# A change to a kernel

A Trainium2 kernel in raw Bass. Each change is traced through the code before it is run; then its result is given, and at the end why.

## The inputs

From the reference program:

~~~python
kernel_name = 'mk_metaformer_d2_conv_nchw512_r4_33ca97'
~~~

The reference program's inputs, by name, type and shape:

~~~text
x: float32 [16, 128, 32, 32]
L0_conv_se_w1: float32 [8, 128]
L0_conv_se_b1: float32 [8]
L0_conv_se_w2: float32 [128, 8]
L0_conv_se_b2: float32 [128]
L0_conv_down_w: float32 [128, 256]
L0_conv_gus: float32 [1024, 32, 32]
L0_ffn_Wg: float32 [128, 8]
L0_ffn_W1: float32 [8, 128, 384]
L0_ffn_W2: float32 [8, 384, 128]
L0_ffn_W3: float32 [8, 128, 384]
L0_ffn_b3: float32 [8, 384]
L1_conv_codebook: float32 [1024]
L1_conv_bias: float32 [128]
L1_ffn_gate_w: float32 [8, 128]
L1_ffn_w1: float32 [8, 128, 512]
L1_ffn_b1: float32 [8, 512]
L1_ffn_w2: float32 [8, 512, 128]
L1_ffn_b2: float32 [8, 128]
~~~

## The kernel

This version passes the check below. Parts that the changes do not touch are left out, as marked.

~~~python
from contextlib import ExitStack
import concourse.bass as bass
from concourse import mybir
F32 = mybir.dt.float32
I32 = mybir.dt.int32
U32 = mybir.dt.uint32
ALU = mybir.AluOpType
ACT = mybir.ActivationFunctionType
AX_X = mybir.AxisListType.X
P = 128
class Order:
    def __init__(self, eng, sem, visit, per, before=0):
        self.eng, self.sem, self.base, self.per, self.k = eng, sem, before + visit * per, per, 0
    def step(self, ins):
        ins.then_inc(self.sem, 1)
        self.k += 1
    def settle(self):
        self.eng.wait_ge(self.sem, self.base + self.k)
    def link(self, ins):
        self.step(ins)
        self.settle()
    def end(self):
        assert self.k == self.per, (self.sem, self.k, self.per)
RSQRT_LINKS = 10
def rsqrt(v, order, x, y_int, tmp, out_ins, begin=True, end=True):
    y = y_int.bitcast(F32)
    if begin:
        order.link(v.tensor_scalar(y_int, x.bitcast(I32), 1, None, ALU.arith_shift_right))
        order.link(v.tensor_scalar(y_int, y_int, -1, 0x5F3759DF, ALU.mult, ALU.add))
    for n in range(0 if begin else 1, 3 if end else 1):
        order.link(v.scalar_tensor_tensor(out=tmp, in0=y, scalar=-0.5, in1=y, op0=ALU.mult, op1=ALU.mult))
        order.link(v.tensor_tensor(tmp, tmp, x, ALU.mult))
        if n < 2:
            order.link(v.scalar_tensor_tensor(out=y, in0=tmp, scalar=1.5, in1=y, op0=ALU.add, op1=ALU.mult))
    return out_ins(tmp, y) if end else None
class Arena:
    def __init__(self, tensor, words):
        self.tensor, self.words, self.at = tensor, words, 0
    def take(self, *shape, parts=P):
        n = 1
        for s in shape:
            n *= s
        ap = self.tensor[0:parts, self.at:self.at + n]
        self.at += n
        assert self.at <= self.words, ("SBUF is full", self.at, self.words)
        if len(shape) == 2:
            ap = ap.rearrange("p (a b) -> p a b", a=shape[0])
        elif len(shape) == 3:
            ap = ap.rearrange("p (a b c) -> p a b c", a=shape[0], b=shape[1])
        return ap
def repeat(eng, first, last, body):
    body(first)
    with eng.Fori(first + 1, last) as turn:
        body(turn)
STAT_LINKS = 7
def token_stats(v, order, st, mean, var, tmp, eps, n):
    even, odd, even2, odd2 = (st[:, 0:n, c] for c in (1, 4, 2, 5))
    order.step(v.tensor_tensor(mean, even, odd, ALU.add))
    order.step(v.tensor_tensor(tmp, even, odd, ALU.subtract))
    order.link(v.tensor_tensor(var, even2, odd2, ALU.add))
    order.step(v.tensor_scalar(mean, mean, 0.5, None, ALU.mult))
    order.link(v.tensor_tensor(tmp, tmp, tmp, ALU.mult))
    order.link(v.scalar_tensor_tensor(out=var, in0=tmp, scalar=P / 4, in1=var, op0=ALU.mult, op1=ALU.add))
    order.link(v.tensor_scalar(var, var, 1.0 / P, eps, ALU.mult, ALU.add))
B, C, HW = 16, 128, 1024
IMG = 32
NBLK = B * HW // P
KB = HW // P
PAIRS = B // 2
E8 = 8
# ... lines 71 to 77 stand in the diff
PT = RING // 2
PAIR = 2 * P
KC = KB // 2
G_VISITS = (3, 3, 2)
GROUPS = len(G_VISITS)
G_BLOCKS = tuple(2 * KB * n for n in G_VISITS)
G_FIRST = tuple(sum(G_BLOCKS[:g]) for g in range(GROUPS))
G_PAIRS = tuple(-(-(n + E8 - 1) // PT) * PT for n in G_BLOCKS)
P_FIRST = tuple(sum(G_PAIRS[:g]) for g in range(GROUPS))
# ... lines 87 to 100 stand in the diff
ROW_W = P + 6
ID, RSTD, SHIFT, SLOT0, W0, DW = range(P, ROW_W)
NOWHERE = 1 << 20
# ... lines 104 to 109 stand in the diff
KER = 7
CODES = 1024
CG = 8
NCG = C // CG
EDGE = KER // 2
DX = 2 * IMG - 1
# ... lines 116 to 118 left out
def metaformer(nc, x, se_w1, se_b1, se_w2, se_b2, down_w, gus, moe_wg, moe_w1, moe_w2, moe_w3, moe_b3,
               codebook, conv_bias, gate_w, ffn_w1, ffn_b1, ffn_w2, ffn_b2, out):
    hid = se_w1.shape[0]
    with ExitStack() as ctx:
        sems = {}
        def sem(name):
            if name not in sems:
                sems[name] = ctx.enter_context(nc.semaphore(name))
            return sems[name]
        WORDS = 53200
        arena = Arena(ctx.enter_context(nc.sbuf_tensor("arena", [P, WORDS], F32)), WORDS)
        tp = [ctx.enter_context(nc.psum_tensor(f"tp{i}", [P, 1024], F32)) for i in range(2)]
        zp = [ctx.enter_context(nc.psum_tensor(f"zp{i}", [P, 512], F32)) for i in range(2)]
        gp = [ctx.enter_context(nc.psum_tensor(f"gp{i}", [P, 512], F32)) for i in range(2)]
        rows = arena.take(NBLK, ROW_W)
        xt = rows[:, :, 0:P]
# ... lines 135 to 145 left out
        gate_sum = arena.take(E8)
# ... lines 147 to 155 left out
        slot = arena.take(2, NBLK)
        weight = arena.take(2, NBLK)
        row_id = arena.take(NBLK)
# ... lines 159 to 167 stand in the diff
        mask = arena.take(6, IMG)
        npad = arena.take(KB)
        w1t_se = arena.take(hid)
# ... lines 171 to 176 left out
        xs = [arena.take(2, KB, XS_W) for _ in range(2)]
# ... lines 178 to 193 left out
        arena.at = phase
        arena.at = phase + NBLK * P
        w13 = arena.take(PT, 2, F0)
        tiles_in = arena.take(RING, ROW_W)
        act_h = [arena.take(FC0, PAIR) for _ in range(2)]
        tok_t = [arena.take(PAIR) for _ in range(2)]
# ... lines 200 to 202 left out
        tok_n = [arena.take(2, P) for _ in range(2)]
        second = arena.take(RING)
# ... lines 205 to 211 stand in the diff
        rsi_c = arena.take(2 * KB)
# ... lines 213 to 225 stand in the diff
        fb1 = [arena.take(FC1) for _ in range(2)]
        fb2 = [arena.take(P) for _ in range(2)]
        quad_in = [arena.take(QT, ROW_W) for _ in range(CT // QT)]
        quad_n = [arena.take(QT, P) for _ in range(2)]
        quad_second = arena.take(CT // QT, QT)
        quad_at = arena.take(CT // QT, QT)
        quad_t = [arena.take(QT * P) for _ in range(2)]
        hid_t = [arena.take(FC1, QT * P) for _ in range(2)]
        y_quad = [arena.take(QT, P) for _ in range(2)]
# ... lines 235 to 245 stand in the diff
        results = scratch("results", 2 * TOKENS, P)
        codes = scratch("codes", CODES + P)
        taps = scratch("taps", IMG, C, KER, IMG)
        code_idx = e_hot[:, 0, 0, :]
        code_val = e_hot[:, 0, 1, :]
        tap_w, tap_sign = (e_tmp[0:KER * KER, n].rearrange("p k e -> p (k e)")[:, 0:P] for n in range(2))
        early = rows.rearrange("p k w -> p (k w)")
# ... lines 253 to 260 left out
        banks = [tp[0][:, 0:512], tp[0][:, 512:1024], tp[1][:, 0:512], tp[1][:, 512:1024],
# ... lines 262 to 267 left out
        def pipeline(eng, visit, route=None, aside=None):
# ... lines 269 to 279 left out
        def _(sp):
            ld = lambda dst, src: sp.dma_start(dst, src, allow_slow_non_contiguous=True).then_inc(sem("const_in"), 16)
# ... lines 282 to 290 left out
            def aside(n):
                if n == 0:
# ... lines 293 to 298 left out
                    for row in range(KER * KER):
                        at = code_place(KER - 1 - row // KER, KER - 1 - row % KER)
# ... lines 301 to 306 left out
            part = G_PAIRS[1] // 2
# ... lines 308 to 310 left out
            def visit(i, s, front, mid, back):
                if front and not (isinstance(i, int) and i == PAIRS - 1):
                    sp.wait_ge(sem("f1_done"), 2 * i + 2)
                    sp.dma_start(xc, x[bass.ds(2 * i + 2, 2)].rearrange("b c p -> c b p")).then_inc(sem("x_in"), 16)
# ... lines 315 to 331 left out
            sp.wait_ge(sem("lg_ready"), PAIRS)
# ... lines 333 to 335 left out
            def all_sent(stages):
                for j in range(SENDS_AHEAD):
                    sp.wait_ge(sem(f"sent{j}"), 16 * SENT[stages - 1] // SENDS_AHEAD)
# ... lines 339 to 348 left out
            def load_results(dst, name, n, u):
                blocks = dst[u].shape[1]
                sp.dma_start(dst[u].rearrange("p k s c -> p k (s c)"), by_token[:, bass.ds(blocks * n, blocks), :]
                             ).then_inc(sem(name), 16)
            def load_toep(g):
# ... lines 354 to 360 stand in the diff
            for T in range(PT):
                load_weights(T)
            all_sent(1)
            for T in range(PT):
                load_pair(T, 0, T)
            for T, g, n in PAIR_LIST[PT:]:
                if g and n == 0:
                    all_sent(g + 1)
# ... lines 369 to 374 left out
                if T - 2 in CHUNK_AT:
                    c = CHUNK_AT[T - 2]
                    if c == 0:
# ... lines 378 to 383 stand in the diff
                        for q in range(RING):
                            sp.wait_ge(sem(f"y_out{q}"), 16 * P_FIRST[g] // PT)
                    load_results([y_in], "y_in0", c, 0)
                    if c < 20:
# ... lines 388 to 404 stand in the diff
                                 (fb1[s], ffn_b1[bass.ds(e, 1)].rearrange("e (c f) -> f (e c)", f=P)),
                                 (fb2[s], ffn_b2[bass.ds(e, 1)].partition_broadcast(P))):
# ... lines 407 to 413 stand in the diff
                    sp.wait_ge(sem(f"yq_out{m}"), 64 * (2 * pair + s))
                    sp.dma_start(quad_in[m], slots[GROUPS][bass.ds((2 * per * pair + per * s + m) * QT * P, QT * P), :]
# ... lines 416 to 418 left out
            with sp.Fori(1, E8 // 2) as pair:
# ... lines 420 to 432 left out
        def _(pool):
            g = nc.gpsimd
            n = [0]
            def link(ins):
                n[0] += 1
                ins.then_inc(sem("pool_own"), 1)
                pool.wait_ge(sem("pool_own"), n[0])
# ... lines 440 to 473 left out
            link(g.memset(npad[P - IMG:P, KB - 1:KB], 2.0))
            link(g.iota(t32[:, 0:1].bitcast(I32), pattern=[[0, 1]], base=0, channel_multiplier=1))
            g.memset(t32[:, 4:5], 0.0).then_inc(sem("pool_const"), 1)
            pool.wait_ge(sem("code_idx"), 1)
            for a in range(CODES // P):
                g.indirect_dma_start(code_val[:, a:a + 1], None, codebook.rearrange("(n a) -> n a", a=1),
                                     bass.IndirectOffsetOnAxis(ap=code_idx[:, a:a + 1].bitcast(U32), axis=0),
                                     bounds_check=CODES - 1, oob_is_err=False).then_inc(sem("codes_in"), 16)
            def alone(name, count):
                pool.wait_ge(sem(name), count)
# ... lines 484 to 491 stand in the diff
                                     rows[:, blk, :], None, bounds_check=slots[m].shape[0] - 1, oob_is_err=False
                                     ).then_inc(sem(f"sent{j % SENDS_AHEAD}"), 16)
            def burst(r, first, blocks):
# ... lines 495 to 501 stand in the diff
            pool.wait_ge(sem("taps_made"), 1)
            pool.wait_ge(sem("slots_ready"), 1)
            for n in range(0, G_BLOCKS[0], BURST):
                burst(0, n, BURST)
            pool.wait_ge(sem("fill_out1"), 16 * 4)
# ... lines 507 to 512 stand in the diff
            assert sum(beside) == len(later)
            done = 0
            for T, grp, n in PAIR_LIST:
                if T < len(beside):
                    for r, blk, k in later[done:done + beside[T]]:
# ... lines 518 to 523 stand in the diff
                for q in (2 * (T % PT), 2 * (T % PT) + 1):
# ... lines 525 to 548 stand in the diff
            with pool.Fori(0, E8 // 2) as pair:
                for n in range(2 * per):
                    m, u = n % per, n % 2
                    alone("yq_ready", 2 * per * pair + n + 1)
                    for q in range(QT):
                        g.indirect_dma_start(results, bass.IndirectOffsetOnAxis(ap=quad_at[:, m, q:q + 1].bitcast(U32), axis=0),
# ... lines 555 to 557 left out
        def _(pe):
# ... lines 559 to 567 left out
            for j in range(8):
                dst = tp[j % 2]
# ... lines 570 to 575 left out
            def visit(i, s, front, mid, back):
                c = 1 - s
                def product(j):
# ... lines 579 to 582 left out
                    dst = zp[j % 2][:, 0:2 * P].rearrange("p (b c) -> p b c", b=2)
# ... lines 584 to 587 left out
                    t.matmul(dst, w2t, g2r[c][:, :, j, :], start=False, stop=True).then_inc(sem("z_done"), 1)
# ... lines 589 to 601 left out
                if back:
                    for b in range(2):
# ... lines 604 to 613 left out
                        if b == 0:
                            pe.wait_ge(sem("g2_ready"), 8 * (i if front else PAIRS))
                            if i in (5, PAIRS):
                                pe.wait_ge(sem("ranks_read"), 1 + (5, PAIRS).index(i))
                            if isinstance(i, int) and i > PAIRS:
                                pe.wait_ge(sem("lg_raw"), i - 2)
                        for k in range(KB):
                            at = 2 * P + E8 * (KB * b + k)
# ... lines 622 to 647 left out
                if front:
# ... lines 649 to 655 left out
                    for b in range(2):
# ... lines 657 to 668 left out
                        for kk in range(4):
# ... lines 670 to 672 left out
                            for k in (2 * kk, 2 * kk + 1):
                                dst = gp[kk % 2][:, 256 * (k % 2):256 * (k % 2) + P + 1]
# ... lines 675 to 686 left out
            def ranks(r):
                pe.wait_ge(sem("picked"), r + 1)
                if r < GROUPS:
                    pe.wait_ge(sem("g2_ready"), (40, 64, 64)[r])
                    pe.wait_ge(sem("lg_ready"), (3, 6, 8)[r])
# ... lines 692 to 698 stand in the diff
                if n == 1:
                    pe.wait_ge(sem("tapw_ready"), 1)
# ... lines 701 to 704 left out
            ranks(2)
            pe.wait_ge(sem("moe_in"), 32)
            pe.wait_ge(sem("ranks_read"), GROUPS)
# ... lines 708 to 744 left out
            for T, g, n in PAIR_LIST:
# ... lines 746 to 749 left out
                    up(T + 1)
                gate(T)
# ... lines 752 to 781 stand in the diff
                for k in range(KB):
                    m = t.transpose(tp[u][:, P * k:P * k + P], xt[:, KB * n + k, :], ident)
                m.then_inc(sem("x3_t_done"), 1)
            def chunk_logits(n, u):
                pe.wait_ge(sem("tnc4_ready"), n + 1)
                if n >= 2:
                    pe.wait_ge(sem("lg4_raw"), n - 1)
                for k in range(KB):
                    m = t.matmul(zp[u][:, E8 * k:E8 * k + P], tnc4[u][:, k, :],
                                 gate_s.rearrange("p (a e) -> p a e", a=1).to_broadcast([P, P // E8, E8]), start=True, stop=True)
                m.then_inc(sem("lg4_done"), 1)
            def router(turn, last=False):
                chunk_up(2 * turn + 1, 1)
                chunk_logits(2 * turn, 0)
# ... lines 796 to 808 stand in the diff
                pe.wait_ge(sem("quad_n_ready"), Q + 1)
                if not first:
# ... lines 811 to 821 left out
            def expert_pair(pair, first, last):
                for n in range(2 * per):
# ... lines 824 to 834 left out
                    if not (first and n == 0):
                        if not (first and n < 3):
                            pe.wait_ge(sem("yq_ready"), Q - 2)
                        quad_down(Q - 1, 1 - u, ((n - 1) // per) % 2)
# ... lines 839 to 845 stand in the diff
                expert_pair(pair, False, False)
            expert_pair(E8 // 2 - 1, False, True)
            pe.wait_ge(sem("yq_ready"), E8 * CT // QT)
            def output(turn):
                for u in range(2):
                    pe.wait_ge(sem("fin_ready"), 2 * turn + u + 1)
                    if not isinstance(turn, int):
# ... lines 853 to 858 left out
        def _(act):
            A = nc.scalar.activation
            def visit(i, s, front, mid, back):
# ... lines 862 to 880 left out
                if back:
                    for b in range(2):
                        act.wait_ge(sem("d1_done"), 2 * (i - 2) + b + 1)
                        if b == 0 and isinstance(i, int) and i == PAIRS + 1:
                            act.wait_ge(sem("taps_out"), 16 * IMG)
# ... lines 886 to 908 left out
                if front:
                    act.wait_ge(sem("se2_done"), i + 1)
                    A(gatey, gp[0][:, 8:10], ACT.Sigmoid, bias=b2_se).then_inc(sem("gate_ready"), 1)
# ... lines 912 to 916 left out
                    for b in range(2):
                        for kk in range(4):
# ... lines 919 to 923 left out
                            src = tp[kk // 2][:, 512 * (kk % 2):512 * (kk % 2) + 512].rearrange("p (a w) -> p a w", a=2)
# ... lines 925 to 930 left out
                if 2 <= i < 6:
                    act.wait_ge(sem("taps_made"), 1)
                    for n in range(IMG // 4):
                        col = IMG // 4 * (i - 2) + n
                        act.dma_start(taps[bass.ds(col, 1)].rearrange("i c y x -> (i c) y x"),
# ... lines 936 to 942 stand in the diff
            pipeline(act, visit, weights)
            def hidden_out(T, u):
                act.wait_ge(sem("h_done"), 2 * T + 1)
                A(act_h[u][:, 0:2, :].rearrange("p c f -> p (c f)"), tp[0][:, 0:2 * PAIR], ACT.Silu
                  ).then_inc(sem("silu_ready"), 1)
                act.wait_ge(sem("h_done"), 2 * T + 2)
                A(act_h[u][:, 2, :], h_ps[2], ACT.Silu).then_inc(sem("silu_ready"), 1)
            def tok_t_out(T, u):
                act.wait_ge(sem("tok_t_done"), T + 1)
                A(tok_t[u], gp[0][:, PAIR * u:PAIR * u + PAIR], ACT.Copy).then_inc(sem("tok_t_ready"), 1)
            def tok_n_out(T):
                p = T % PT
                act.wait_ge(sem(f"tile_in{p}"), 16 * (T // PT + 1))
                for q in range(2):
                    src = tiles_in[:, 2 * p + q, :]
                    last = A(tok_n[T % 2][:, q, :], src[:, 0:P], ACT.Identity, bias=src[:, SHIFT:SHIFT + 1],
                             scale=src[:, RSTD:RSTD + 1])
                last.then_inc(sem("tok_n_ready"), 1)
# ... lines 961 to 968 stand in the diff
            tok_n_out(0)
            tok_n_out(1)
# ... lines 971 to 985 left out
            for n in range(TAIL):
                blk = G_FIRST[2] + KB * n
                normalise(CHUNKS + n + 1, blk, blk + KB, True)
            def chunk_out(n, u):
                act.wait_ge(sem("x3_t_done"), n + 1)
                if not (isinstance(n, int) and n < 2):
                    act.wait_ge(sem("lg4_done"), n - 1)
                A(tnc4[u].rearrange("p a b -> p (a b)"), tp[u][:, :], ACT.Copy).then_inc(sem("tnc4_ready"), 1)
            def logits_out(n, u):
                act.wait_ge(sem("lg4_done"), n + 1)
                A(logits[:, bass.ds(KB * n, KB), :], zp[u][:, 0:KB * E8].rearrange("p (k e) -> p k e", e=E8), ACT.Copy
                  ).then_inc(sem("lg4_raw"), 1)
            def router(turn, last=False):
                chunk_out(2 * turn + 1, 1)
                logits_out(2 * turn, 0)
# ... lines 1001 to 1012 stand in the diff
                A(quad_t[u], gp[0][:, :], ACT.Copy).then_inc(sem("quad_t_ready"), 1)
            def gelu_pair(pair, last):
                for n in range(2 * per):
                    Q, u, s = 2 * per * pair + n, n % 2, n // per
                    for c in range(FC1):
                        act.wait_ge(sem("hq_done"), 4 * Q + c + 1)
                        A(hid_t[u][:, c, :], tp[c // 2][:, 512 * (c % 2):512 * (c % 2) + 512], ACT.Gelu,
# ... lines 1020 to 1026 left out
            def output(turn):
                for u in range(2):
# ... lines 1029 to 1032 left out
                    A(fin_t[u], tp[u][:, 0:512], ACT.Copy).then_inc(sem("fin_t_ready"), 1)
# ... lines 1034 to 1037 left out
            for u in range(2):
                act.wait_ge(sem(f"out_done{u}"), 16 * (NBLK // 8))
        @block.vector
        def _(dve):
            v = nc.vector
            cst = Order(dve, sem("dve_const"), 0, 12)
# ... lines 1044 to 1066 left out
            def visit(i, s, front, mid, back):
                if back:
                    o = Order(dve, sem("dve_zstat"), i - 2, 16)
# ... lines 1070 to 1095 left out
                if front:
# ... lines 1097 to 1100 left out
                    o = Order(dve, sem("dve_front"), i, 2 + STAT_LINKS + RSQRT_LINKS)
# ... lines 1102 to 1114 left out
                if back:
                    o = Order(dve, sem("dve_back"), i - 2, 6 + STAT_LINKS + RSQRT_LINKS)
                    blk = 2 * KB * (i - 2)
                    blks = bass.ds(blk, 2 * KB)
# ... lines 1119 to 1131 left out
                    wide = lambda z: z.to_broadcast([P, 2 * KB, E8])
                    lg = logits[:, blks, :]
# ... lines 1134 to 1137 left out
                    v.tensor_tensor(lg, lg, lg_off, ALU.add).then_inc(sem("lg_ready"), 1)
                    o.end()
                if front:
# ... lines 1141 to 1146 left out
                    for b in range(2):
# ... lines 1148 to 1156 left out
                        o = Order(dve, sem("dve_g2"), 2 * i + b, 8)
                        if b or not (isinstance(i, int) and i == 0):
                            dve.wait_ge(sem("g2_ready"), 4 * (2 * i + b))
                        for kk in range(4):
                            dve.wait_ge(sem("at_done"), 4 * (2 * i + b) + kk + 1)
                            src = gp[kk % 2][:, :].rearrange("p (a w) -> p a w", a=2)
# ... lines 1163 to 1169 left out
            def aside(n):
                if n == 1:
                    o = Order(dve, sem("dve_taps"), 0, 3)
# ... lines 1173 to 1180 left out
                    v.tensor_copy(tap_line[:, :, IMG - 1 - EDGE:IMG + EDGE],
                                  gp[0][:, 0:KER * KER].rearrange("p (y x) -> p y x", y=KER)).then_inc(sem("taps_made"), 1)
# ... lines 1183 to 1189 stand in the diff
                best, second, gap, pick = (top[:, n, 0:blocks] for n in range(4))
# ... lines 1191 to 1197 stand in the diff
                    o.link(v.tensor_reduce(value, src, AX_X, ALU.max))
                    o.link(v.tensor_tensor(work, src, wide(value), ALU.is_equal))
                    o.link(v.tensor_tensor(work, work, per_e(prefer), ALU.mult))
                    o.link(v.tensor_reduce(pick, work, AX_X, ALU.max))
                    o.link(v.tensor_tensor(hot, work, wide(pick), ALU.is_equal))
                first_of(best, lg, hots[0])
                o.link(v.scalar_tensor_tensor(out=both, in0=hots[0], scalar=-3.0e38, in1=lg, op0=ALU.mult, op1=ALU.add))
# ... lines 1205 to 1214 left out
                v.tensor_tensor(place, place, rank, ALU.add).then_inc(sem("ranks_read"), 1)
                dve.wait_ge(sem("ranks_read"), r + 1)
# ... lines 1217 to 1269 left out
            def flags_begin(T, n):
                p, part = T % PT, slice(2 * (T % PT), 2 * (T % PT) + FLAGS)
# ... lines 1272 to 1275 left out
            def flags_end(T):
                N, part = T // 2, slice(2 * (T % PT), 2 * (T % PT) + FLAGS)
                dve.wait_ge(sem("flagged"), N + 1)
                v.tensor_tensor(y_w[:, part], tiles_in[:, part, DW], second[:, part], ALU.mult).then_inc(sem("w_step"), 1)
                v.tensor_tensor(row_no[:, part], tiles_in[:, part, ID], second[:, part], ALU.add)
                dve.wait_ge(sem("w_step"), N + 1)
                v.tensor_tensor(y_w[:, part], y_w[:, part], tiles_in[:, part, W0], ALU.add).then_inc(sem("w_own"), 2)
# ... lines 1283 to 1313 left out
            def add_expert(n, which, place):
                at = xt[:, bass.ds(place.shape[1] * n, place.shape[1]), :]
                return v.tensor_tensor(at, at, place[:, :, which, :], ALU.add)
            def scales(o, mean, rstd, blocks, begin, end, chunks):
# ... lines 1318 to 1321 left out
                if end:
                    o.link(last)
                    v.scalar_tensor_tensor(out=mean, in0=mean, scalar=-1.0, in1=rstd, op0=ALU.mult, op1=ALU.mult
                                           ).then_inc(sem("stats3"), chunks)
                    o.end()
            def chunk_sum(n, part):
                o, blocks = sums[0], KC
                mean, rstd = (z[:, bass.ds(blocks * n, blocks)] for z in (mean_2, rstd_2))
                if part == 0:
                    o = sums[0] = Order(dve, sem("dve_sum"), n, SUM_LINKS)
                    dve.wait_ge(sem("y_in0"), 16 * (n + 1))
                    o.step(add_expert(n, 0, y_in))
                elif part == 1:
                    o.settle()
                    add_expert(n, 1, y_in).then_inc(sem("x2_ready"), 1)
                elif part == 2:
                    dve.wait_ge(sem("x2_ready"), n + 1)
# ... lines 1339 to 1342 left out
                elif part == 3:
                    o.settle()
                    token_stats(v, o, st_c, mean, var_c[:, 0:blocks], rst_c[:, 0:blocks], 1e-6, blocks)
                else:
                    scales(o, mean, rstd, blocks, part == 4, part == 5, 1)
            for T, g, n in PAIR_LIST:
                pair_tiles(T, n)
                for k in range(CADENCE[g] or 0):
                    if T - k in CHUNK_AT:
                        parts = {4: ((0,), (1,), (2, 3), (4, 5)), 3: ((0, 1), (2, 3), (4, 5))}[CADENCE[g]][k]
# ... lines 1353 to 1361 stand in the diff
                    add_expert(first // KB + u, 1, y_in8[u]).then_inc(sem("x2_ready"), 1)
                dve.wait_ge(sem("x2_ready"), CHUNKS + 2 * turn + 2)
                v.memset(idle[:, 0:1], 0.0)
                for k in range(2 * KB):
                    last = v.bn_stats(st_c[:, k, :], xt[:, first + k, :])
                o.link(last)
# ... lines 1368 to 1412 stand in the diff
                dve.wait_ge(sem(f"quad_in{m}"), 16 * (2 * pair + n // per + 1))
                v.tensor_tensor(quad_second[:, m, :], quad_in[m][:, :, SLOT0], own[:, bass.ds(QT * Q, QT)], ALU.not_equal
                                ).then_inc(sem("quad_flagged"), 1)
                if not (isinstance(pair, int) and pair == 0 and n < 2):
                    dve.wait_ge(sem("quad_t_done"), Q - 1)
                for q in range(QT):
                    last = v.tensor_scalar(quad_n[u][:, q, :], quad_in[m][:, q, 0:P], quad_in[m][:, q, RSTD:RSTD + 1],
                                           quad_in[m][:, q, SHIFT:SHIFT + 1], ALU.mult, ALU.add)
# ... lines 1421 to 1440 left out
            def final_sum(turn, j):
                n, u = FIN_RING * turn + j, j % 2
                o = Order(dve, sem("dve_final"), n, 1)
# ... lines 1444 to 1465 left out
def kernel(**inputs):
# ... lines 1467 to 1473 left out
    for name in _INS:
# ... lines 1475 to 1477 left out
        args.append(nc.dram_tensor(f"in_{name}", a.shape, _mybir.dt.from_np(a.dtype), kind="ExternalInput").ap())
    args.append(nc.dram_tensor("out", (B, C, HW), F32, kind="ExternalOutput").ap())
# ... lines 1480 to 1482 left out
~~~

## The check

Each version is built for the chip and then run in the instruction-level simulator with its race detector on. The run must end, and the outputs must be finite and agree with the reference within bounds. A version can fail by a data race, a semaphore race, a deadlock, NaN or inf, wrong values, a read of memory that it has not written, or a refusal by the build. The simulator fills memory that was never written with NaN and refuses most reads of bytes that still belong to an earlier tile.

## Change 1, to the kernel above

~~~diff
--- before.py
+++ after.py
@@ -71,7 +71,6 @@
 WIN = 6 * IMG
 XS_W = 132
 HALO = HW + 2 * IMG
-GB = NBLK // 2
 F0 = 384
 FC0 = F0 // P
 RING = 8
@@ -87,14 +86,17 @@
 NP = sum(G_PAIRS)
 CHUNKS = (G_BLOCKS[0] + G_BLOCKS[1]) // KC
 TAIL = G_BLOCKS[2] // KB
-SENT = [2 * sum((G_BLOCKS + (GB, GB))[:n + 1]) for n in range(GROUPS + 2)]
+R_BLOCKS, R_FIRST = 2 * G_BLOCKS, 2 * G_FIRST
+SENT = [2 * sum(R_BLOCKS[:r + 1]) for r in range(2 * GROUPS)]
+AB = G_FIRST[2]
+AB_STEPS, C_STEPS, C_BANKS = C // 4, C // 4, 6
 F1 = 512
 FC1 = F1 // P
 CAP = -(-5 * B * HW // (4 * E8))
 CT = CAP // P
 assert CT * P == CAP
-EARLY = 6
-TURN4 = 4 * KB
+MOST = max(G_BLOCKS)
+BIAS_BESIDE = {1: 0, 4: 1, 7: 2, 13: 3, 19: 4, 25: 5, 10: 6, 16: 7, 22: 8, 28: 9, 34: 10}
 QT = 4
 FIN_RING = 4
 FIN_SEMS = (("y_in0", CHUNKS + TAIL // 2), ("y_in1", TAIL // 2), ("yf_in0", 0), ("yf_in1", 0))
@@ -104,6 +106,7 @@
 SENDS_AHEAD = 8
 SENDS_BESIDE = (range(0, 48), range(48, 56), range(56, 104))
 BURST = 3
+CALM = (48, 12, 0)
 FLAGS = RING // 2
 assert all(n % PT == 0 for n in G_PAIRS) and KC == 4
 TOKENS = B * HW
@@ -159,9 +162,9 @@
         own = arena.take(E8 * CT)
         fill = arena.take(ROW_W)
         routing = arena.at
-        top = arena.take(4, GB)
-        e_hot = arena.take(2, GB, E8)
-        e_tmp = arena.take(3, GB, E8)
+        top = arena.take(4, MOST)
+        e_hot = arena.take(2, MOST, E8)
+        e_tmp = arena.take(3, MOST, E8)
         phase = arena.at
         wg = arena.take(8, KB, P)
         w2t = arena.take(P)
@@ -205,7 +208,7 @@
         y_w = arena.take(RING)
         row_no = arena.take(RING)
         row_at = arena.take(RING)
-        arena.at = max(arena.at, phase + NBLK * P + 2 * CG * 12 * IMG + 2 * KB * 2 * P)
+        arena.at = max(arena.at, phase + NBLK * P + CG * 12 * IMG + P * (NBLK - AB) + 2 * KB * 2 * P)
         mean_2, rstd_2 = arena.take(NBLK), arena.take(NBLK)
         var_c = arena.take(2 * KB)
         st_c = arena.take(2 * KB, 6)
@@ -213,13 +216,16 @@
         rst_c = arena.take(2 * KB)
         conv_b = arena.take(P)
         arena.at = phase
-        xn = arena.take(2, P, NBLK // 2)
-        toep = [arena.take(CG, 12, IMG) for _ in range(2)]
+        xn_ab = arena.take(P, AB)
+        toep = [arena.take(CG, 12, IMG)]
+        arena.at = phase + NBLK * P
+        toep.append(arena.take(CG, 12, IMG))
+        xn_c = arena.take(P, NBLK - AB)
         y_in8 = [arena.take(KB, 2, P) for _ in range(2)]
         arena.at = routing
         y_in = arena.take(KB // 2, 2, P)
         arena.at = phase
-        lg_off4 = arena.take(TURN4, E8)
+        lg_off4 = arena.take(MOST, E8)
         tnc4 = [arena.take(KB, P) for _ in range(2)]
         fw1 = [arena.take(F1) for _ in range(2)]
         fw2 = [arena.take(FC1, P) for _ in range(2)]
@@ -235,11 +241,11 @@
         y_fin = [arena.take(KB // 2, 2, P) for _ in range(FIN_RING)]
         fin = [arena.take(KB // 2, P) for _ in range(2)]
         fin_t = [arena.take(KB // 2 * P) for _ in range(2)]
-        mean_r = arena.take(TURN4)
-        var_r = arena.take(TURN4)
-        st_r = arena.take(TURN4, 6)
-        rsi_r = arena.take(TURN4)
-        rst_r = arena.take(TURN4)
+        mean_r = arena.take(MOST)
+        var_r = arena.take(MOST)
+        st_r = arena.take(MOST, 6)
+        rsi_r = arena.take(MOST)
+        rst_r = arena.take(MOST)
         def scratch(name, *shape):
             return nc.dram_tensor(name, shape, F32, kind="Internal").ap()
         slots = [scratch(f"slots_{g}", G_PAIRS[g] * PAIR, ROW_W) for g in range(GROUPS)] + [scratch("slots_cap", E8 * CAP, ROW_W)]
@@ -354,7 +360,7 @@
                 if g >= 2:
                     sp.wait_ge(sem("conv_done"), CG // 4 * (g - 1))
                 for y in range(4):
-                    src = taps[:, CG * g:CG * g + CG].rearrange("i c a x -> i c (a x)")
+                    src = taps[:, CG * (g % NCG):CG * (g % NCG) + CG].rearrange("i c a x -> i c (a x)")
                     sp.dma_start(toep[g % 2][IMG * y:IMG * y + IMG, :, y + 1:y + 1 + KER].rearrange("p c a x -> p c (a x)"), src
                                  ).then_inc(sem(f"toep_in{g % 2}"), 16)
             sp.wait_ge(sem("slots_ready"), 1)
@@ -378,6 +384,9 @@
                         sp.wait_ge(sem("weighed"), GROUPS)
                         sp.dma_start(conv_b, conv_bias.rearrange("(a c) -> a c", a=1).partition_broadcast(P)
                                      ).then_inc(sem("convb_in"), 16)
+                        sp.wait_ge(sem("taps_out"), 16 * IMG)
+                        sp.wait_ge(sem("toep_zero"), 1)
+                        load_toep(0)
                     else:
                         sp.wait_ge(sem("x2_ready"), c)
                     if c * KC in G_FIRST:
@@ -388,17 +397,17 @@
                         fill_slots(GROUPS, E8 * CT // 20 * c, E8 * CT // 20)
             for q in range(RING):
                 sp.wait_ge(sem(f"y_out{q}"), 16 * NP // PT)
-            for n in range(TAIL):
-                if n >= 2:
-                    sp.wait_ge(sem("x2_ready"), CHUNKS + n - 1)
+            for n in range(2):
+                load_results(y_in8, f"y_in{n}", CHUNKS // 2 + n, n)
+            sp.wait_ge(sem("toep_zero"), 2)
+            for g in range(1, 6):
+                load_toep(g)
+            for n in range(2, TAIL):
+                sp.wait_ge(sem("x2_ready"), CHUNKS + n - 1)
                 load_results(y_in8, f"y_in{n % 2}", CHUNKS // 2 + n, n % 2)
-            sp.wait_ge(sem("taps_out"), 16 * IMG)
-            for g in range(2):
-                sp.wait_ge(sem("toep_zero"), g + 1)
+            for g in range(6, 2 * NCG):
                 load_toep(g)
-            for g in range(2, NCG):
-                load_toep(g)
-            sp.wait_ge(sem("x3_ready"), C // 4)
+            sp.wait_ge(sem("x3_ready"), AB_STEPS)
             def load_expert(e, s):
                 for dst, src in ((fw1[s], ffn_w1[bass.ds(e, 1)].rearrange("e d f -> d (e f)")),
                                  (fw2[s], ffn_w2[bass.ds(e, 1)].rearrange("e (c f) d -> f (e c) d", f=P)),
@@ -407,7 +416,7 @@
                     sp.dma_start(dst, src, allow_slow_non_contiguous=True).then_inc(sem(f"expert_in{s}"), 16)
             load_expert(0, 0)
             load_expert(1, 1)
-            all_sent(GROUPS + 2)
+            all_sent(2 * GROUPS)
             per = CT // QT
             def load_quads(pair, s):
                 for m in range(per):
@@ -484,8 +493,8 @@
                 if not isinstance(count, int):
                     pool.sem_inc(sem("passed"), 1)
             def send(r, n, k):
-                m, j = min(r, GROUPS), SENT[r] - 2 * (G_BLOCKS + (GB, GB))[r] + 2 * n + k
-                blk = (G_FIRST + (0, GB))[r] + n
+                m, j = min(r, GROUPS), SENT[r] - 2 * R_BLOCKS[r] + 2 * n + k
+                blk = R_FIRST[r] + n
                 if j >= SENDS_AHEAD:
                     pool.wait_ge(sem(f"sent{j % SENDS_AHEAD}"), 16 * (j // SENDS_AHEAD))
                 g.indirect_dma_start(slots[m], bass.IndirectOffsetOnAxis(ap=slot[:, k, blk:blk + 1].bitcast(U32), axis=0),
@@ -495,7 +504,7 @@
                 for n in range(first, first + blocks):
                     for k in range(2):
                         send(r, n, k)
-                last = SENT[r] - 2 * G_BLOCKS[r] + 2 * (first + blocks) - 1
+                last = SENT[r] - 2 * R_BLOCKS[r] + 2 * (first + blocks) - 1
                 for j in range(last - 2 * blocks + 1, last + 1):
                     pool.wait_ge(sem(f"sent{j % SENDS_AHEAD}"), 16 * (j // SENDS_AHEAD + 1))
             pool.wait_ge(sem("fill_out0"), 16 * 3)
@@ -507,6 +516,11 @@
             pool.wait_ge(sem("slots_ready"), 2)
             for n in range(0, G_BLOCKS[1] // 2, BURST):
                 burst(1, n, BURST)
+            def add_bias(n, chunks):
+                pool.wait_ge(sem("xn3_ready"), chunks)
+                part = xt[:, KB * n:KB * n + KB, :]
+                g.tensor_tensor(part, part, conv_b.rearrange("p (a c) -> p a c", a=1).to_broadcast([P, KB, P]), ALU.add
+                                ).then_inc(sem("biased"), 1)
             later = [(1, n, k) for n in range(G_BLOCKS[1] // 2, G_BLOCKS[1]) for k in range(2)]
             later += [(2, n, k) for n in range(G_BLOCKS[2]) for k in range(2)]
             beside = [1] * len(SENDS_BESIDE[0]) + [2] * len(SENDS_BESIDE[1]) + [1] * len(SENDS_BESIDE[2])
@@ -518,6 +532,7 @@
                         if r == 2 and blk == k == 0:
                             pool.wait_ge(sem("fill_out2"), 16 * 2)
                             pool.wait_ge(sem("slots_ready"), 3)
+                            g.memset(toep[0].rearrange("p a b c -> p (a b c)"), 0.0).then_inc(sem("toep_zero"), 1)
                         send(r, blk, k)
                     done += beside[T]
                 pool.wait_ge(sem("y_ready"), T + 1)
@@ -525,24 +540,22 @@
                     g.indirect_dma_start(results, bass.IndirectOffsetOnAxis(ap=row_at[:, q:q + 1].bitcast(U32), axis=0),
                                          y_tiles[:, q, :], None, bounds_check=2 * TOKENS - 1, oob_is_err=False
                                          ).then_inc(sem(f"y_out{q}"), 16)
+                if grp == 2 and n in BIAS_BESIDE:
+                    pool.wait_ge(sem("convb_in"), 16)
+                    add_bias(BIAS_BESIDE[n], 2 * BIAS_BESIDE[n] + 2)
+            add_bias(CHUNKS // 2 - 1, CHUNKS)
             for q in range(RING):
                 pool.wait_ge(sem(f"y_out{q}"), 16 * NP // PT)
-            for n in range(2):
-                g.memset(toep[n].rearrange("p a b c -> p (a b c)"), 0.0).then_inc(sem("toep_zero"), 1)
-            pool.wait_ge(sem("convb_in"), 16)
-            def add_bias(n, chunks):
-                alone("xn3_ready", chunks)
-                part = xt[:, bass.ds(KB * n, KB), :]
-                g.tensor_tensor(part, part, conv_b.rearrange("p (a c) -> p a c", a=1).to_broadcast([P, KB, P]), ALU.add
-                                ).then_inc(sem("biased"), 1)
-            with pool.Fori(0, CHUNKS // 2) as n:
-                add_bias(n, 2 * n + 2)
-            with pool.Fori(CHUNKS // 2, NBLK // KB) as n:
-                add_bias(n, n + CHUNKS // 2 + 1)
+            g.memset(toep[1].rearrange("p a b c -> p (a b c)"), 0.0).then_inc(sem("toep_zero"), 1)
+            for n in range(TAIL):
+                add_bias(CHUNKS // 2 + n, CHUNKS + n + 1)
             pool.wait_ge(sem("fill_out3"), 16 * 20)
-            for r in (GROUPS, GROUPS + 1):
+            for r in range(GROUPS, 2 * GROUPS):
                 pool.wait_ge(sem("slots_ready"), r + 1)
-                for n in range(GB):
+                calm = CALM[r - GROUPS]
+                for n in range(0, calm, BURST):
+                    burst(r, n, BURST)
+                for n in range(calm, R_BLOCKS[r]):
                     for k in range(2):
                         send(r, n, k)
             per = CT // QT
@@ -692,7 +705,7 @@
                 else:
                     pe.wait_ge(sem("ranks_read"), r)
                 mask_r = e_tmp[:, 2].rearrange("p k e -> p (k e)")
-                wide = E8 * (G_BLOCKS + (GB, GB))[r]
+                wide = E8 * R_BLOCKS[r]
                 t.matmul(gp[0][:, 0:wide], upper, mask_r[:, 0:wide], start=True, stop=True)
                 t.matmul(gp[1][:, 0:wide], ones, mask_r[:, 0:wide], start=True, stop=True).then_inc(sem("ranked"), 1)
             def aside(n):
@@ -752,30 +765,27 @@
                 if T:
                     down(T - 1)
             down(NP - 1)
-            pe.wait_ge(sem("xn3_ready"), CHUNKS + TAIL)
+            pe.wait_ge(sem("xn3_ready"), CHUNKS)
             pe.wait_ge(sem("y_ready"), NP)
-            def channels(turn):
-                for n in range(8):
-                    s, cc = (n // 2) % 2, 4 * (n % 2)
-                    if n % 2 == 0:
-                        pe.wait_ge(sem(f"toep_in{s}"), 64 * (2 * turn + n // 4 + 1))
-                    if not isinstance(turn, int):
-                        pe.wait_ge(sem("x3_ready"), 8 * turn)
-                    for c in range(4):
-                        chan = 32 * turn + 4 * n + c
-                        dst = banks[n][:, P * c:P * c + P]
-                        src = xn[:, :, bass.ds(chan, 1), :].rearrange("p h c k -> p h (c k)")
-                        w = toep[s].rearrange("p c a x -> p c (a x)")[:, cc + c]
-                        t.matmul(dst, w[:, P:2 * P], src, start=True, stop=True)
-                        dk = dst.rearrange("p (h b k) -> p h b k", h=2, k=KB)
-                        sk = src.rearrange("p h (b k) -> p h b k", k=KB)
-                        t.matmul(dk[:, :, :, 0:KB - 1], w[:, 0:P], sk[:, :, :, 1:KB], start=False, stop=True,
+            def conv(step, src, images, bank):
+                s, n = (step // 2) % 2, images * KB
+                if step % 2 == 0:
+                    pe.wait_ge(sem(f"toep_in{s}"), 64 * (step // 4 + 1))
+                for c in range(4):
+                    w = toep[s].rearrange("p c a x -> p c (a x)")[:, 4 * (step % 2) + c]
+                    cols, dst = src[:, 4 * (step % AB_STEPS) + c, :], bank[:, n * c:n * c + n]
+                    t.matmul(dst, w[:, P:2 * P], cols, start=True, stop=True)
+                    dk = dst.rearrange("p (b k) -> p b k", k=KB)
+                    sk = cols.rearrange("p (b k) -> p b k", k=KB)
+                    t.matmul(dk[:, :, 0:KB - 1], w[:, 0:P], sk[:, :, 1:KB], start=False, stop=True, skip_group_check=True)
+                    m = t.matmul(dk[:, :, 1:KB], w[:, 2 * P:3 * P], sk[:, :, 0:KB - 1], start=False, stop=True,
                                  skip_group_check=True)
-                        m = t.matmul(dk[:, :, :, 1:KB], w[:, 2 * P:3 * P], sk[:, :, :, 0:KB - 1], start=False, stop=True,
-                                     skip_group_check=True)
-                    m.then_inc(sem("conv_done"), 1)
-            repeat(pe, 0, NCG // 4, channels)
-            pe.wait_ge(sem("x3_ready"), C // 4)
+                m.then_inc(sem("conv_done"), 1)
+            for step in range(AB_STEPS):
+                if step >= 8:
+                    pe.wait_ge(sem("x3_ready"), step - 7)
+                conv(step, xn_ab, AB // KB, banks[step % 8])
+            pe.wait_ge(sem("x3_ready"), AB_STEPS)
             def chunk_up(n, u):
                 if n >= 2:
                     pe.wait_ge(sem("tnc4_ready"), n - 1)
@@ -796,13 +806,25 @@
                 if not last:
                     chunk_up(2 * turn + 2, 0)
                 chunk_logits(2 * turn + 1, 1)
+            last_ab = AB // KB // 2 - 1
             chunk_up(0, 0)
-            for turn in range(EARLY):
-                router(turn)
+            for turn in range(last_ab + 1):
+                router(turn, turn == last_ab)
             ranks(GROUPS)
-            for turn in range(EARLY, NBLK // KB // 2):
+            pe.wait_ge(sem("xn3_ready"), CHUNKS + TAIL)
+            pe.wait_ge(sem("tnc4_ready"), AB // KB)
+            pe.wait_ge(sem("lg4_raw"), AB // KB)
+            for m in range(C_STEPS):
+                if m == C_BANKS:
+                    ranks(GROUPS + 1)
+                if m >= C_BANKS:
+                    pe.wait_ge(sem("x3_ready"), AB_STEPS + m - C_BANKS + 1)
+                conv(AB_STEPS + m, xn_c, (NBLK - AB) // KB, banks[m % C_BANKS])
+            pe.wait_ge(sem("x3_ready"), AB_STEPS + C_STEPS)
+            chunk_up(AB // KB, 0)
+            for turn in range(last_ab + 1, NBLK // KB // 2):
                 router(turn, turn == NBLK // KB // 2 - 1)
-            ranks(GROUPS + 1)
+            ranks(GROUPS + 2)
             per = CT // QT
             def quad_up(pair, n, first=False):
                 Q = 2 * per * pair + n
@@ -839,7 +861,7 @@
                 if last:
                     pe.wait_ge(sem("yq_ready"), Q - 1)
                     quad_down(Q, u, s)
-            pe.wait_ge(sem("ranks_read"), 4)
+            pe.wait_ge(sem("ranks_read"), 2 * GROUPS)
             quad_up(0, 0, first=True)
             expert_pair(0, True, False)
             with pe.Fori(1, E8 // 2 - 1) as pair:
@@ -936,7 +958,7 @@
                                       tap_line[:, :, bass.ds(IMG - 1 - col, IMG)]).then_inc(sem("taps_out"), 16)
             def weights(r):
                 act.wait_ge(sem("gap"), r + 1)
-                first, blocks = (G_FIRST + (0, GB))[r], (G_BLOCKS + (GB, GB))[r]
+                first, blocks = R_FIRST[r], R_BLOCKS[r]
                 part = slice(first, first + blocks)
                 A(weight[:, 0, part], top[:, 2, 0:blocks], ACT.Sigmoid)
                 A(weight[:, 1, part], top[:, 2, 0:blocks], ACT.Sigmoid, scale=-1.0).then_inc(sem("weighed"), 1)
@@ -961,8 +983,7 @@
             def normalise(ready, first, last, end):
                 act.wait_ge(sem("stats3"), ready)
                 for blk in range(first, last):
-                    half, place = (1, blk) if blk < NBLK // 2 else (0, blk - NBLK // 2)
-                    done = A(xn[:, half, :, place], xt[:, blk, :], ACT.Identity,
+                    done = A(xn_ab[:, :, blk] if blk < AB else xn_c[:, :, blk - AB], xt[:, blk, :], ACT.Identity,
                              bias=mean_2[:, blk:blk + 1], scale=rstd_2[:, blk:blk + 1])
                 if end:
                     done.then_inc(sem("xn3_ready"), 1)
@@ -1001,12 +1022,16 @@
                 if not last:
                     chunk_out(2 * turn + 2, 0)
                 logits_out(2 * turn + 1, 1)
+            last_ab = AB // KB // 2 - 1
             chunk_out(0, 0)
-            repeat(act, 0, EARLY, router)
+            for turn in range(last_ab + 1):
+                router(turn, turn == last_ab)
             weights(GROUPS)
-            for turn in range(EARLY, NBLK // KB // 2):
+            weights(GROUPS + 1)
+            chunk_out(AB // KB, 0)
+            for turn in range(last_ab + 1, NBLK // KB // 2):
                 router(turn, turn == NBLK // KB // 2 - 1)
-            weights(GROUPS + 1)
+            weights(GROUPS + 2)
             per = CT // QT
             def quad_t_out(Q, u):
                 act.wait_ge(sem("quad_t_done"), Q + 1)
@@ -1183,7 +1208,7 @@
             route_links = [0]
             def route(r):
                 o = Order(dve, sem("dve_route"), 1, route_links[-1])
-                first, blocks = (G_FIRST + (0, GB))[r], (G_BLOCKS + (GB, GB))[r]
+                first, blocks = R_FIRST[r], R_BLOCKS[r]
                 half = slice(first, first + blocks)
                 wide = lambda z: z.rearrange("p (k e) -> p k e", e=1).to_broadcast([P, blocks, E8])
                 per_e = lambda z: z.rearrange("p (k e) -> p k e", k=1).to_broadcast([P, blocks, E8])
@@ -1191,7 +1216,7 @@
                 work, place, both = (e_tmp[:, n, 0:blocks] for n in range(3))
                 hots = [e_hot[:, k, 0:blocks] for k in range(2)]
                 lg = logits[:, half, :]
-                dve.wait_ge(sem("lg_ready" if r < GROUPS else "lg4_ready"), (3, 6, 8, 2, 4)[r])
+                dve.wait_ge(sem("lg_ready" if r < GROUPS else "lg4_ready"), (3, 6, 8, 1, 2, 3)[r])
                 if r:
                     dve.wait_ge(sem("weighed"), r)
                 def first_of(value, src, hot):
@@ -1353,9 +1378,9 @@
                         for part in parts:
                             chunk_sum(CHUNK_AT[T - k], part)
             y_out_of(NP - 1)
-            for turn in range(TAIL // 2):
+            def tail_sum(turn):
                 o = Order(dve, sem("dve_sum"), turn, 4 + STAT_LINKS + RSQRT_LINKS, CHUNKS * SUM_LINKS)
-                first = G_FIRST[2] + 2 * KB * turn
+                first = AB + 2 * KB * turn
                 for u in range(2):
                     dve.wait_ge(sem(f"y_in{u}"), 16 * ((1 - u) * CHUNKS + turn + 1))
                     o.link(add_expert(first // KB + u, 0, y_in8[u]))
@@ -1368,45 +1393,52 @@
                 mean, rstd = (z[:, first:first + 2 * KB] for z in (mean_2, rstd_2))
                 token_stats(v, o, st_c, mean, var_c, rst_c, 1e-6, 2 * KB)
                 scales(o, mean, rstd, 2 * KB, True, True, 2)
-            dve.wait_ge(sem("biased"), NBLK // KB)
-            with dve.Fori(0, NCG // 4) as turn:
-                for n in range(8):
-                    dve.wait_ge(sem("conv_done"), 8 * turn + n + 1)
-                    for h in range(2):
-                        half = slice(NBLK // 2 * h, NBLK // 2 * (h + 1))
-                        other = slice(NBLK // 2 * (1 - h), NBLK // 2 * (2 - h))
-                        at = xt[:, half, bass.ds(32 * turn + 4 * n, 4)]
-                        last = v.tensor_tensor(at, at, banks[n].rearrange("p (c k) -> p k c", c=4)[:, other, :], ALU.add)
-                    last.then_inc(sem("x3_ready"), 1)
-            dve.wait_ge(sem("x3_ready"), C // 4)
-            def router(turn):
-                o = Order(dve, sem("dve_router"), turn, 6 + STAT_LINKS + RSQRT_LINKS)
-                blks = slice(TURN4 * turn, TURN4 * turn + TURN4)
-                wide = lambda z: z.to_broadcast([P, TURN4, E8])
-                for k in range(TURN4):
-                    last = v.bn_stats(st_r[:, k, :], xt[:, TURN4 * turn + k, :])
+            def conv_add(step, first, last, bank):
+                dve.wait_ge(sem("conv_done"), step + 1)
+                chan = 4 * (step % AB_STEPS)
+                at = xt[:, first:last, chan:chan + 4]
+                v.tensor_tensor(at, at, bank[:, 0:4 * (last - first)].rearrange("p (c k) -> p k c", c=4), ALU.add
+                                ).then_inc(sem("x3_ready"), 1)
+            dve.wait_ge(sem("biased"), AB // KB)
+            for step in range(AB_STEPS):
+                conv_add(step, 0, AB, banks[step % 8])
+                if step in (7, 15):
+                    tail_sum(step // 8)
+            dve.wait_ge(sem("x3_ready"), AB_STEPS)
+            def router(r):
+                o = Order(dve, sem("dve_router"), r, 6 + STAT_LINKS + RSQRT_LINKS)
+                first, n = G_FIRST[r], G_BLOCKS[r]
+                blks = slice(first, first + n)
+                wide = lambda z: z.to_broadcast([P, n, E8])
+                for k in range(n):
+                    last = v.bn_stats(st_r[:, k, :], xt[:, first + k, :])
                 o.link(last)
                 o.step(v.memset(idle[:, 0:1], 0.0))
-                token_stats(v, o, st_r, mean_r, var_r, rst_r, 1e-5, TURN4)
-                last = rsqrt(v, o, var_r, rsi_r.bitcast(I32), rst_r,
+                mean, var, rsi, rst = (z[:, 0:n] for z in (mean_r, var_r, rsi_r, rst_r))
+                token_stats(v, o, st_r, mean, var, rst, 1e-5, n)
+                last = rsqrt(v, o, var, rsi.bitcast(I32), rst,
                              lambda t, y: v.scalar_tensor_tensor(out=rows[:, blks, RSTD], in0=t,
                                                                  scalar=1.5, in1=y, op0=ALU.add, op1=ALU.mult))
                 o.link(last)
-                o.link(v.scalar_tensor_tensor(out=rows[:, blks, SHIFT], in0=mean_r, scalar=-1.0, in1=rows[:, blks, RSTD],
+                o.link(v.scalar_tensor_tensor(out=rows[:, blks, SHIFT], in0=mean, scalar=-1.0, in1=rows[:, blks, RSTD],
                                               op0=ALU.mult, op1=ALU.mult))
                 lg = logits[:, blks, :]
-                o.step(v.tensor_tensor(lg_off4, wide(rows[:, blks, SHIFT:SHIFT + 1]),
-                                       gate_sum.rearrange("p (k e) -> p k e", k=1).to_broadcast([P, TURN4, E8]), ALU.mult))
-                dve.wait_ge(sem("lg4_raw"), TURN4 // KB * (turn + 1))
+                o.step(v.tensor_tensor(lg_off4[:, 0:n, :], wide(rows[:, blks, SHIFT:SHIFT + 1]),
+                                       gate_sum.rearrange("p (k e) -> p k e", k=1).to_broadcast([P, n, E8]), ALU.mult))
+                dve.wait_ge(sem("lg4_raw"), (first + n) // KB)
                 o.link(v.tensor_tensor(lg, lg, wide(rows[:, blks, RSTD:RSTD + 1]), ALU.mult))
-                v.tensor_tensor(lg, lg, lg_off4, ALU.add).then_inc(sem("lg4_ready"), 1)
+                v.tensor_tensor(lg, lg, lg_off4[:, 0:n, :], ALU.add).then_inc(sem("lg4_ready"), 1)
                 o.end()
             router(0)
+            route(GROUPS)
             router(1)
-            route(GROUPS)
+            route(GROUPS + 1)
+            dve.wait_ge(sem("biased"), NBLK // KB)
+            for m in range(C_STEPS):
+                conv_add(AB_STEPS + m, AB, NBLK, banks[m % C_BANKS])
+            dve.wait_ge(sem("x3_ready"), AB_STEPS + C_STEPS)
             router(2)
-            router(3)
-            route(GROUPS + 1)
+            route(GROUPS + 2)
             per = CT // QT
             def quad_norm(pair, n):
                 Q, m, u = 2 * per * pair + n, n % per, n % 2
~~~

### Trace

1. The diff in order.
- Constants: GB, EARLY and TURN4 go. R_BLOCKS/R_FIRST double the groups, giving six routes. AB=96, AB_STEPS=C_STEPS=32, C_BANKS=6, MOST=48, plus BIAS_BESIDE and CALM.
- Routing buffers: `top`, `e_hot`, `e_tmp` shrink from 64 to 48 blocks.
- Arena: `xn` becomes `xn_ab` at phase and `xn_c` after `toep[1]`. `toep[0]` follows `xn_ab`. `lg_off4` and the `*_r` statistics are resized.
- SP: toep loads move earlier and interleave with the `y_in8` loads.
- Pool: bias adds run beside the pairs, the toep memsets are split, and routes 3 to 5 send.
- PE: `conv` in two passes, with routers 0 and 1 between them.
- ACT: `normalise` targets and router order change.
- DVE: `tail_sum` sits inside the conv loop, routers and routes go per group, then the second conv.

2. Group numbers. NBLK=128 and KB=8, so G_BLOCKS=(48,48,32) and G_FIRST=(0,48,96). G_PAIRS=(56,56,40), NP=152, CHUNKS=24, TAIL=4. CAP=2560 and CT=20. SENT has six entries, ending at 2*256=512. `all_sent(2 * GROUPS)` reads index 5, which is legal.

3. Can the bias adds run before their blocks are normalised? `add_bias(BIAS_BESIDE[n], 2 * BIAS_BESIDE[n] + 2)` covers blocks 8n..8n+7, which are chunks 2n and 2n+1 of four blocks each. For n=0 it waits for 2, for n=6 it waits for 14, and the final n=11 waits for CHUNKS=24. Each wait covers exactly the chunks that read those blocks. `biased` reaches 12, then 16 after the tail; DVE waits for 12 and later 16. The text of CHUNK_AT is left out, so the exact pair at which each chunk finishes is not judged.

4. Does the toep/`y_in8` order on SP deadlock? SP loads `y_in8` 0 and 1, then g=1..5. The strictest wait is g=5 at `conv_done` >= CG//4*(g-1)=8. Steps 0..7 need g=0..3 only and use banks 0..7 without a wait. After step 7 DVE runs `tail_sum(0)`, which raises `x2_ready` by 2. That frees `load_results` n=2,3, whose waits are 25 and 26. Then g=6 onward is loaded for step 12. `tail_sum(1)` comes after step 15. The order is satisfiable.

5. toep memory. `toep[0]` occupies phase+12288..15360, below the MoE buffers at phase+16384. Its memset follows `slots_ready` 3. `toep[1]` sits at phase+16384..19456, over `w13`. Its memset follows `y_out` at 16*152/4=608 on all eight semaphores, so every pair has left. SP waits for `toep_zero` 2 before g=1. The MoE bytes are dead by then.

6. PSUM in the second pass. `banks[m % C_BANKS]` uses six banks; `ranks(GROUPS + 1)` at m=6 writes `gp[0]` and `gp[1]`. The printed start of `banks` is the four tp halves, and the rest of that line is left out. Reuse at m>=6 waits for `x3_ready` 32+m-5, the add that read bank m-6. PE also waits for `tnc4_ready` 12 and `lg4_raw` 12 before overwriting the router banks.

7. New lifetime question: `xn_c` must live until the second conv, while routers 0 and 1 run first. Which of the last-phase buffers share its bytes? `xn_c` starts at phase+16384+3072=phase+19456 and holds 128*32=4096 words, ending at phase+23552.

8. The last layout from `arena.at = phase`, all of it printed, in words:
- `lg_off4` 384, to 384
- `tnc4` 2048, to 2432
- `fw1` 1024, to 3456
- `fw2` 1024, to 4480
- `fb1` 8 and `fb2` 256, to 4744
- `quad_in` 5*4*134=2680, to 7424
- `quad_n` 1024, to 8448
- `quad_second` and `quad_at` 40, to 8488
- `quad_t` 1024, to 9512
- `hid_t` 4096, to 13608
- `y_quad` 1024, to 14632
- `y_fin` 4*1024, to 18728
- `fin` 1024 and `fin_t` 1024, to 20776
- `mean_r` 48, `var_r` 48, `st_r` 288, `rsi_r` 48, `rst_r` 48, to 21256.

So the router statistics occupy phase+20776..21256, inside `xn_c`. As channels of 32 words, offset 1320 is channel 41 and offset 1799 is channel 56. No line between these takes resets `arena.at`.

9. Who writes and reads them? ACT writes `xn_c[:, :, blk - AB]` across all 128 channels in the four tail `normalise` calls, after `stats3` 25..28. DVE writes `v.bn_stats(st_r[:, k, :], ...)` in `router(0)`, then `mean_r`, `var_r`, `rst_r`. PE reads `xn_c` in `conv(AB_STEPS + m, ...)`, channels 40 to 59 at m=10..14.

10. Does anything order ACT's tail writes before DVE's `router(0)` writes? Before `bn_stats`, DVE waits for `biased` 12 (Pool, `xn3_ready` up to 24), `conv_done` up to 32, `y_in` and its own semaphores. PE's first pass waits for `xn3_ready` 24, not 25..28. SP waits for `x2_ready`, raised by DVE itself. The first DVE wait carrying ACT's progress past the tail is `lg4_raw`, after `bn_stats` and the moments are written. So the ACT and DVE writes to these words are unordered. The architecture page of the Trainium skill states that engines run in parallel, synchronise only through semaphores, and that unsynced access to the same memory is a hazard.

11. Values even on a lucky order: if ACT finishes first, `router(0)` and `router(1)` replace channels 41..56 of `xn_c` with statistics, and conv convolves those for images 12 to 15. PE starts after `ranks(GROUPS)`, which waits for `picked`, hence after `router(0)`. `router(1)` writes only meet PE's m=0..5 (channels 0..23), and m=6 waits behind `ranks(GROUPS + 1)`. So the values are wrong too.

12. Other last-phase writes: `load_expert` fills phase+2432..4744 after `x3_ready` 32, within the finished `xn_ab`. `tnc4` and `lg_off4` also lie there, after the same wait. These close.

13. Space. The MoE peak formula grows by 1024 words while the routing buffers shrink by 704. The persistent total depends on left-out takes and cannot be formed.

14. Weighing. The overlap of `st_r` and its companions with the live `xn_c` is fixed by addresses. The first effect is an ACT write and a DVE write to the same SBUF words with no semaphore between them; the wrong convolution values follow later. The forecast is failure by a data race, with wrong values as the alternative should that pair escape the detector.

Verdict before the run: it fails with a data race (chance of passing: 5 in 100).

### Result

The version failed with a data race.

~~~text
RaceCondition: Single-core race (core 0)
WRITE(arena) without proper synchronization with prior op WRITE(arena) which is Activation instruction #1135, but this WRITE is only synchronized with Activation instructions through #1126.
Prior Instruction I-22068 : ACT Activation wait:S[stats3]>=26 out=[dt.float32@arena_set+41536:[[53200, 128], [32, 128]]] in=[dt.float32@arena_set+13936:[[53200, 128], [1, 128]], dt.float32@arena_set+49824:[[53200, 128], [1, 1]], dt.float32@arena_set+49952:[[53200, 128], [1, 1]], 0] func=ActivationFunctionType.Identity 
Current Instruction I-33390 : DVE BNStats wait:S[x3_ready]>=32 out=[dt.float32@arena_set+42944:[[53200, 128], [1, 6]]] in=[dt.float32@arena_set:[[53200, 128], [1, 128]]] 
~~~

## Trying a fix

Steps 8 to 10 found this: ACT's write at +41536 is `xn_c` for block 104, and DVE's BNStats at +42944 is `st_r` block 0, inside `xn_c`. The router statistics need words outside `xn_c` that stay free; taking them after `conv_b` leaves the schedule intact.

~~~diff
--- before.py
+++ after.py
@@ -216,4 +216,9 @@
         rst_c = arena.take(2 * KB)
         conv_b = arena.take(P)
+        mean_r = arena.take(MOST)
+        var_r = arena.take(MOST)
+        st_r = arena.take(MOST, 6)
+        rsi_r = arena.take(MOST)
+        rst_r = arena.take(MOST)
         arena.at = phase
         xn_ab = arena.take(P, AB)
@@ -242,9 +247,4 @@
         fin = [arena.take(KB // 2, P) for _ in range(2)]
         fin_t = [arena.take(KB // 2 * P) for _ in range(2)]
-        mean_r = arena.take(MOST)
-        var_r = arena.take(MOST)
-        st_r = arena.take(MOST, 6)
-        rsi_r = arena.take(MOST)
-        rst_r = arena.take(MOST)
         def scratch(name, *shape):
             return nc.dram_tensor(name, shape, F32, kind="Internal").ap()
~~~

The message puts `mean_2` at word 49720, so `conv_b` ends at 50248 and the moved 480 words end at 50728, below 53200. `xn_c` ends at 45624, so all five buffers miss it, and no other late buffer reaches them. Front-phase buffers may have used these words, but are finished by `router(0)`. The remaining risk is a second fault, such as the left-out part of `banks` or of `CHUNK_AT`; the space itself looks safe. Chance of passing: 86 in 100.

The patched version passed the check.

The pass bears out the cause and the left-out lines that the forecast weighed: the rest of `banks` and `CHUNK_AT`. It cures the fault by giving the statistics their own words and adds no wait, so the overlap of ACT's tail with `router(0)` stays. It gives up 480 words of the arena that the last layout had shared. The patched version was not run on a chip.

## Why change 1 failed

The rule, from the message and the architecture page of the Trainium skill, is that accesses by different engines to the same words, at least one of them a write, need a semaphore between them.

Before the change, PE waited for `xn3_ready` at CHUNKS + TAIL before its convolution, and DVE waited for `x3_ready` at C // 4 before `router`. All of ACT's normalised blocks were thus written and read before the statistics were.

A chip would be harmed (not run): in either order one write destroys the other's words, and conv reads channels 40 to 59 of `xn_c` (m=10 to 14) only after `router(1)`, which follows a `lg4_raw` wait and so the tail `normalise`, has put its statistics in channels 41 to 56.

The trace in hindsight. The forecast was right. Steps 8 to 10 decided it: the layout sum that puts `st_r` inside `xn_c`, then the search for a wait that carries ACT past its tail. Their arithmetic stands on recount, and the message's offsets confirm it.

Steps 3 and 6 left CHUNK_AT and the rest of `banks` unjudged, since those lines are left out. Step 13 could not form the space total. The patched version keeps the change's schedule and needs 480 more words above `conv_b`, so its pass settles those doubts for the checker. Step 11's wrong values stay not run on the failing version; with the statistics moved, that overlap is gone from the patched version.

To carry over. When a change keeps a buffer alive into a later phase whose layout restarts at the same base, add up the later layout word by word against that buffer. Where words are shared, look for waits that order the old buffer's writes and its last read before the new layout's first write to those words. A wait for the writer alone would not have saved `xn_c`, because conv reads it after `router(0)` and `router(1)`.
